# Transposing and evacuating the row norms early in the first block, and the PSUM handover around it

A Trainium2 kernel in raw Bass, reviewed for correctness before it was run.

## The reference

~~~python
import numpy as np
import jax
import jax.numpy as jnp
def _softmax(x, axis=-1):
    return jax.nn.softmax(x, axis=axis)
def _gelu(x):
    return jax.nn.gelu(x, approximate=True)
def _silu(x):
    return jax.nn.silu(x)
def _sigmoid(x):
    return jax.nn.sigmoid(x)
def _layernorm(x, axis=-1, eps=1e-05):
    m = jnp.mean(x, axis=axis, keepdims=True)
    v = jnp.var(x, axis=axis, keepdims=True)
    return (x - m) / jnp.sqrt(v + eps)
def _scatter_add(tgt, idx, src, axis=0):
    return tgt.at[idx].add(src)
def _segment_sum(src, seg, n):
    return jax.ops.segment_sum(src, seg, n)
kernel_name = 'mk_adj_resnorm_d2_adj_r2_215f1f'
def setup_inputs(seed: int=0):
    np.random.seed(seed)
    _w = jnp.asarray
    def _rec_inputs():
        import jax
        import jax.numpy as jnp
        _gk = jax.random.key(seed)
        x = -0.000929 + 1 * jax.random.normal(jax.random.fold_in(_gk, 1), (4096, 128), jnp.float32)
        _w = (1.0 + jnp.arange(4096, dtype=jnp.float32)) ** (-0.5)
        _w = _w / _w.mean()
        _pij = jnp.clip(0.000488281 * _w[:, None] * _w[None, :], 0.0, 1.0)
        _a = jax.random.uniform(jax.random.fold_in(_gk, 2), (4096, 4096)) < _pij
        _a = jnp.logical_or(_a, jnp.eye(4096, dtype=bool))
        _af = _a.astype(jnp.float32)
        adj = _af
        return (x, adj)
    x, adj = _rec_inputs()
    def _L0_gnn_setup():
        import jax, jax.numpy as jnp
        import numpy as np
        N = 4096
        D = 128
        EDGE_P = 0.005
        key = jax.random.key(seed)
        kx, ka, kb = jax.random.split(key, 3)
        x = jax.random.normal(kx, (N, D), dtype=jnp.float32)
        adj = (jax.random.uniform(ka, (N, N)) < EDGE_P).astype(jnp.float32)
        adj = jnp.maximum(adj, jnp.eye(N, dtype=jnp.float32))
        beta = jax.random.uniform(kb, (1,), dtype=jnp.float32)
        return {'x': x, 'adj': adj, 'beta': beta}
    _L0_gnn_all = _L0_gnn_setup()
    _L0_gnn_in = {k: v for k, v in _L0_gnn_all.items() if k in ('beta',)}
    del _L0_gnn_all
    def _L1_gnn_setup():
        import jax, jax.numpy as jnp
        import numpy as np
        N = 5000
        IN_C = 128
        OUT_C = 128
        key = jax.random.key(seed)
        k1, k2, k3 = jax.random.split(key, 3)
        x = jax.random.normal(k1, (N, IN_C), dtype=jnp.float32)
        edge_index = jax.random.uniform(k2, (N, N), dtype=jnp.float32)
        limit = float(np.sqrt(6.0 / (IN_C + OUT_C)))
        weight = jax.random.uniform(k3, (IN_C, OUT_C), dtype=jnp.float32, minval=-limit, maxval=limit)
        return {'x': x, 'edge_index': edge_index, 'weight': weight}
    _L1_gnn_all = _L1_gnn_setup()
    _L1_gnn_in = {k: v for k, v in _L1_gnn_all.items() if k in ('weight',)}
    del _L1_gnn_all
    return {'x': x, 'adj': adj, 'L0_gnn_beta': _L0_gnn_in['beta'], 'L1_gnn_weight': _L1_gnn_in['weight']}
def reference(x, adj, L0_gnn_beta, L1_gnn_weight):
    import jax
    import jax.numpy as jnp
    def _L0_gnn_ref(x, adj, beta):
        import jax, jax.numpy as jnp
        import numpy as np
        N = 4096
        D = 128
        EDGE_P = 0.005
        norm2 = jnp.linalg.norm(x, axis=1, keepdims=True)
        cos = beta[0] * (x @ x.T) / (norm2 @ norm2.T + 1e-07)
        masked = cos + (1.0 - adj) * -1000000000.0
        P = jax.nn.softmax(masked, axis=1)
        return P @ x
    def _L1_gnn_ref(x, edge_index, weight):
        import jax, jax.numpy as jnp
        import numpy as np
        N = 5000
        IN_C = 128
        OUT_C = 128
        support = jnp.matmul(x, weight)
        output = jnp.matmul(edge_index, support)
        return output
    x = _layernorm(x + _L0_gnn_ref(x, adj, L0_gnn_beta), axis=-1)
    x = _layernorm(x + _L1_gnn_ref(x, adj, L1_gnn_weight), axis=-1)
    return x
_drawn_inputs = setup_inputs
def setup_inputs(seed=0):
    import zlib
    import numpy as np
    out = dict(_drawn_inputs(seed))
    spreads = {}
    factors = {}
    for name, (base, spread) in spreads.items():
        noise = np.random.default_rng([zlib.crc32(name.encode()), seed]).standard_normal(out[name].shape)
        drawn = base * np.exp(spread * noise) if base else spread * noise
        out[name] = jnp.asarray(drawn.astype(out[name].dtype))
    for name, factor in factors.items():
        out[name] = (out[name] * factor).astype(out[name].dtype)
    return out
~~~

## The kernel before

This version failed with a data race:

~~~text
PsumBankConflict: PSUM bank conflict (core 0): Activation READ(psum) and the earlier PE WRITE(psum) both use PSUM bank 7, partitions 0-31, and nothing orders them: the earlier instruction is PE instruction #75 and engine Activation is only synchronized with PE instructions through #59. Two engines may not access one 2048-byte PSUM bank within the same 32-partition quadrant at the same time, reads included and whether or not their bytes overlap (here partitions 0-127 on PE and 0-31 on Activation): the bank is one single-ported RAM per partition and the hardware does not arbitrate. On trn2 the NEFF runs to completion and NRT reports TRAINIUM_NC_ERROR_TYPE_PSUM_COLLISION (NRT_EXEC_COMPLETED_WITH_ERR, code 1004), a colliding read can return corrupted data and a colliding Activation or DVE write is mostly dropped; measured for every pairing of a PE write, an Activation read or write and a DVE read or write in one block, clean across quadrants and across banks. Order the two with a semaphore wait, or put them on different banks. (neuron-cc's scheduler fences such pairs, in a pass concourse does not run; Tile serializes the accesses to each PSUM bank.)
Prior Instruction I-5539 :  PE Matmult out=[dt.float32@psum_set+3584:[[4096, 128], [1, 129]]] in=[dt.float16@xaug_set+257:[[8224, 128], [1, 129]], dt.float16@el_set+769:[[4096, 128], [2, 128]]] start_tensor_calc=False stop_tensor_calc=False tile_size=(128, 128) tile_position=(0, 0)  update:S[pv_done]++1
[cut]
~~~

Parts that the change does not touch are left out, as marked.

~~~python
from contextlib import ExitStack
import concourse.bass as bass
from concourse import mybir
F32 = mybir.dt.float32
F16 = mybir.dt.float16
U8 = mybir.dt.uint8
U16 = mybir.dt.uint16
F8 = mybir.dt.float8e4
I32 = mybir.dt.int32
ALU = mybir.AluOpType
ACT = mybir.ActivationFunctionType
AX = mybir.AxisListType
RMAX = bass.bass_isa.ReduceOp.max
P = 128
EPS_LN = 1e-5
EPS_COS = 1e-7
def resnorm_graph_kernel(nc, x, adj, beta, weight, x1_dram, x1p_dram, q_dram, adj8_dram, out):
    N, D = x.shape
    BI = 512
    NB = N // BI
    IT = BI // P
    NT = N // P
    NP = NT // 2
    NPAIR = NB * NP
    LAG = 3
    RING = 4
    XC = 2 * D + 1
    HB = BI // 2
    HT = IT // 2
    NC = 4
    CT = NT // NC
    MP = 4
    FIRST = [(0, 1), (1, 1), (2, 2)]
    EPRE = 2.0 ** 5
    ECAST = 2.0 ** 10
    LSC = 2.0 ** 11
    USC = 2.0 ** 15
    assert D == P and NP % RING == 0
    with ExitStack() as ctx:
        def sb(name, shape, dt):
            return ctx.enter_context(nc.sbuf_tensor(name, shape, dt))
        def sem(name):
            return ctx.enter_context(nc.semaphore(name))
# ... lines 44 to 46 left out
        E = sb("E", [P, RING, 2, BI], F32)
# ... lines 48 to 52 left out
        q_row = sb("q_row", [P, BI], F32)
        q_T = sb("q_T", [NT, P], F32)
        flag = sb("flag", [P, 1], I32)
        x1p = sb("x1p", [P, IT, 2, D], F16)
        w_sb = sb("w_sb", [P, D], F32)
        ident = sb("ident", [P, P], F32)
        n2 = sb("n2", [P, NT], F32)
        rn = sb("rn", [P, NT], F32)
# ... lines 61 to 88 left out
        psum = ctx.enter_context(nc.psum_tensor("psum", [P, 8, 512], F32))
        S = [psum[:, 2 * s:2 * s + 2, :] for s in range(2)]
        O = [psum[:, 4 + t, :] for t in range(IT)]
        BT = [psum[:, s, :] for s in range(2)]
        C = [psum[:, 2 + s, :] for s in range(2)]
# ... lines 94 to 103 left out
        consts = sem("consts")
        q_filled = sem("q_filled")
        q_moved = sem("q_moved")
        q_stored = sem("q_stored")
        q_row_in = sem("q_row_in")
# ... lines 109 to 115 left out
        rn_done = sem("rn_done")
        norms = sem("norms")
        ext_step = sem("ext_step")
        ext_turned = sem("ext_turned")
# ... lines 120 to 127 left out
        uT_filled = sem("uT_filled")
        uT_hi = sem("uT_hi")
        uT_lo = sem("uT_lo")
        s_filled = sem("s_filled")
        e_done = sem("e_done")
        masked = sem("masked")
        hi_done = sem("hi_done")
        lo_done = sem("lo_done")
        pv_done = sem("pv_done")
        o_lo_read = sem("o_lo_read")
        o_read = sem("o_read")
        chain = sem("chain")
        stats_done = sem("stats_done")
        rstd_done = sem("rstd_done")
        shift_done = sem("shift_done")
        x1_done = sem("x1_done")
        x1_stored = sem("x1_stored")
        x1_hi = sem("x1_hi")
        x1_split = sem("x1_split")
        x1p_stored = sem("x1p_stored")
        x1p_in = [sem(f"x1p_in{g}") for g in range(4)]
        agg_done = sem("agg_done")
        half_summed = sem("half_summed")
        last_rows = sem("last_rows")
        sum_moved = sem("sum_moved")
        c_done = sem("c_done")
        c_read = sem("c_read")
        x1_in = [sem(f"x1_in{b}") for b in range(2)]
        y_done = sem("y_done")
        y_half_stored = sem("y_half_stored")
        y_stored = [sem(f"y_stored{b}") for b in range(2)]
        x_c = x.rearrange("(c p a) d -> p c (a d)", p=P, a=2)
        x_v = x.rearrange("(b g p a) d -> b p g (a d)", p=P, g=HT, a=2)
        out_v = out.rearrange("(b g p a) d -> b p g (a d)", p=P, g=HT, a=2)
        x1_v = x1_dram.rearrange("(p b t) d -> b p t d", p=P, t=IT)
        x1p_v = x1p_dram.rearrange("(p b t) d -> b p t d", p=P, t=IT)
        x1p_l = x1p_dram.rearrange("(p t) d -> p t d", p=P)
        q_v = q_dram.rearrange("a (t p) -> (a t) p", p=P)
        adj_v = adj.rearrange("(b i) j -> b i j", i=BI)
        adj8_v = adj8_dram.rearrange("(b i) j -> b i j", i=BI)
        PW = N // MP
        def piece(v, b, c):
            return v[b, :, c * PW:(c + 1) * PW]
        def first_piece(v, f):
            c, n = FIRST[f]
            return v[0, :, c * 2 * P:(c + n) * 2 * P]
        def pieces_in(b, c):
            return 16 * (b if c == 0 else b + 1)
        def rows_in_twos(t):
            return t.rearrange("p (g a) d -> p g (a d)", a=2)
        block = ctx.enter_context(nc.Block())
        def last_block(b):
            return isinstance(b, int) and b == NB - 1
        def later(b):
            return not isinstance(b, int) or b > 0
        def x1_parts(b):
            return x1p_last if last_block(b) else x1p
        UG = NT // 4
        def u_bank(g):
            return 4 + g % 4
        def chunk(c):
            return slice(c * CT, (c + 1) * CT)
        def uT_out(part, g):
            return uT[:, part, g * 512:(g + 1) * 512].rearrange("q (c p a) -> q c a p", c=2, a=2)
        def uT_in(g):
            return psum[:, u_bank(g), :].rearrange("q (c a p) -> q c a p", c=2, a=2)
        q_turned = psum[0:NT, 7, 3 * P:4 * P]
        ext_turn = psum[0:NT, 2, 0:P]
        rows_turn = psum[:, 3, 0:NT]
        @block.sync
        def _(sp):
            for c in range(NC):
                half = slice(c * CT // 2, (c + 1) * CT // 2)
                sp.dma_start(rows_in_twos(xfull)[:, half, :], x_c[:, half, :]).then_inc(x_in[c], 16)
            sp.dma_start(rows_in_twos(xres[:, :, :]), x_v[0]).then_inc(xres_in, 16)
            def load_mask(b):
                if b == NB - 2:
                    sp.wait_ge(uT_filled, UG)
                if b == NB - 1:
                    sp.wait_ge(x_lo, NC)
                for c in range(MP):
                    if b == 0 and c == 0:
                        for f, (k, n) in enumerate(FIRST):
                            sp.wait_ge(first_cast[f], 16)
                            sp.dma_start_transpose(adjT[:, 0, k:k + n, :],
                                                   first_piece(adj8_v, f).bitcast(U16)).then_inc(first_in[f], 16)
                        continue
                    sp.wait_ge(piece_cast[c], pieces_in(b, c))
                    if pieces_in(b, c) > 16:
                        sp.wait_ge(piece_in[c], pieces_in(b - 1, c))
                    sp.dma_start_transpose(adjT[:, b, c * NP // MP:(c + 1) * NP // MP, :],
                                           piece(adj8_v, b, c).bitcast(U16)).then_inc(piece_in[c], 16)
            load_mask(0)
            sp.wait_ge(q_moved, 1)
            sp.dma_start(q_v, q_T[:, :]).then_inc(q_stored, 16)
            sp.wait_ge(q_stored, 16)
            def load_q_row(b):
                if b > 0:
                    sp.wait_ge(masked, NP * b)
                    sp.wait_ge(q_row_in, 16 * b)
                sp.dma_start(q_row[:, :], q_dram[0:1, b * BI:(b + 1) * BI].to_broadcast([P, BI])).then_inc(q_row_in, 16)
            def store_x1(b):
                sp.wait_ge(x1_done, b + 1)
                sp.dma_start(x1_v[b], x1[:, :, :]).then_inc(x1_stored, 16)
            def store_x1p(b):
                sp.wait_ge(x1_split, b + 1)
                sp.dma_start(x1p_v[b], x1p[:, :, :, :].rearrange("p t a d -> p t (a d)")).then_inc(x1p_stored, 16)
            def load_xres(b):
                sp.dma_start(rows_in_twos(xres[:, :, :]), x_v[b]).then_inc(xres_in, 16)
            load_q_row(0)
            load_mask(1)
            for b in range(1, NB):
                load_q_row(b)
                if b + 1 < NB:
                    load_mask(b + 1)
                store_x1(b - 1)
                load_xres(b)
                if b < NB - 1:
                    store_x1p(b - 1)
            sp.wait_ge(s_filled, NPAIR)
            sp.wait_ge(x1p_stored, 16 * (NB - 2))
            for g in range(3):
                s = slice(g * NT // 4, (g + 1) * NT // 4)
                sp.dma_start(x1p_all[:, s, :], x1p_l[:, s, :]).then_inc(x1p_in[g], 16)
            store_x1p(NB - 2)
            sp.wait_ge(x1p_stored, 16 * (NB - 1))
            s = slice(3 * NT // 4, NT - IT)
            sp.dma_start(x1p_all[:, s, :], x1p_l[:, s, :]).then_inc(x1p_in[3], 16)
            store_x1(NB - 1)
            sp.wait_ge(x1_stored, 16 * NB)
            def load_x1(r):
                sp.dma_start(stage[:, r % 2, :, 0:D], x1_v[r]).then_inc(x1_in[r % 2], 16)
            def y_rows(r, t):
# ... lines 261 to 279 left out
        def _(pool):
            nc.gpsimd.memset(ident[:, :], 0.0).then_inc(consts, 1)
            nc.gpsimd.memset(xaug[:, :, D:D + 1], 1.0).then_inc(consts, 1)
            nc.gpsimd.memset(half_pow[:, :], -0.5).then_inc(consts, 1)
            nc.gpsimd.memset(ext[:, :], 0.0).then_inc(consts, 1)
            pool.wait_ge(consts, 4)
            nc.gpsimd.affine_select(out=ident[:, :], in_=ident[:, :], compare_op=ALU.not_equal, fill=1.0,
                                    base=0, pattern=[[-1, P]], channel_multiplier=1).then_inc(consts, 1)
            def cast(k):
# ... lines 289 to 330 left out
        def _(act):
            act.dma_start(col(C_B), beta.rearrange("(a b) -> a b", a=1).to_broadcast([P, 1])).then_inc(beta_in, 16)
            act.dma_start(w_sb[:, :], weight).then_inc(w_in, 16)
            for c in range(1, NC):
                act.wait_ge(x_in[c], 16)
                for t in range(c * CT + CT // 2, (c + 1) * CT):
                    last = nc.scalar.activation(work[:, t, :], xfull[:, t, :], ACT.Square, accum_out=n2[:, t:t + 1])
                last.then_inc(squares_a, 1)
            def uT_hi_part(g):
                act.wait_ge(uT_filled, g + 1)
                nc.scalar.activation(uT_out(0, g), uT_in(g), ACT.Copy).then_inc(uT_hi, 1)
            for g in range(UG // 2):
                uT_hi_part(g)
            act.wait_ge(beta_ready, 2)
            act.wait_ge(flag_set, 1)
            small = act.value_load(flag[0:1, 0:1], min_val=0, max_val=1)
            def exp_pair(b, m):
                n = b * NP + m
                act.wait_ge(s_filled, n + 1)
                act.wait_ge(scaled, (n + 1) * small + 1)
                if later(b) or m >= RING:
                    act.wait_ge(lo_done, n - RING + 1)
                nc.scalar.activation(E[:, m % RING, :, :], S[m % 2], ACT.Exp,
                                     bias=col(C_BB), scale=col(C_BS)).then_inc(e_done, 1)
            def split_hi(b, m):
                n = b * NP + m
                act.wait_ge(masked, n + 1)
                if later(b) or m >= RING:
                    act.wait_ge(pv_done, n - RING + 1)
                nc.scalar.activation(eh[:, m % RING, :, :], E[:, m % RING, :, :], ACT.Copy,
                                     scale=ECAST).then_inc(hi_done, 1)
            def xaug_hi(c):
                act.wait_ge(xs_step, 5)
                nc.scalar.activation(xaug[:, chunk(c), 0:D], xfull[:, chunk(c), :], ACT.Copy,
                                     scale=col(C_XS)).then_inc(x_hi, 1)
            def read_out(b):
                act.wait_ge(pv_done, (b + 1) * NP)
                if later(b):
                    act.wait_ge(o_read, b)
                for half in range(2):
                    nc.scalar.activation(o_lo[:, half * HT:(half + 1) * HT, :],
                                         psum[:, 4 + half * HT:4 + (half + 1) * HT, D:XC],
                                         ACT.Copy).then_inc(o_lo_read, 1)
            def normalise(b, ts):
                if 0 in ts:
                    act.wait_ge(shift_done, b + 1)
                    if later(b):
                        act.wait_ge(x1_stored, 16 * b)
                        act.wait_ge(x1_split, b)
                for t in ts:
                    last = nc.scalar.activation(x1[:, t, :], h[:, t, :], ACT.Identity, bias=shift[:, t:t + 1],
                                                scale=rstd[:, t:t + 1])
                if IT - 1 in ts:
                    last.then_inc(x1_done, 1)
            def split_x1_hi(b):
                act.wait_ge(x1_done, b + 1)
                if later(b) and not last_block(b):
                    act.wait_ge(x1p_stored, 16 * b)
                nc.scalar.activation(x1_parts(b)[:, :, 0, :], x1[:, :, :], ACT.Copy).then_inc(x1_hi, 1)
            for m in range(NP):
                exp_pair(0, m)
                if m % 2 == 0 and m < 2 * NC:
                    xaug_hi(m // 2)
                if m in (1, 2):
                    uT_hi_part(UG // 2 + 2 * m - 2)
                    uT_hi_part(UG // 2 + 2 * m - 1)
                if m > 0:
                    split_hi(0, m - 1)
                if m == LAG:
                    act.wait_ge(q_filled, 1)
                    nc.scalar.activation(q_T[:, :], q_turned, ACT.Copy).then_inc(q_moved, 1)
            for b in range(1, NB):
                for m in range(NP):
                    if m == LAG:
                        read_out(b - 1)
                    exp_pair(b, m)
                    split_hi(b, m - 1)
                    if m in (11, 12, 13, 14):
                        normalise(b - 1, [m - 11])
                    if m == 15:
                        split_x1_hi(b - 1)
            split_hi(NB, -1)
            read_out(NB - 1)
            normalise(NB - 1, range(IT))
            act.wait_ge(s_filled, NPAIR)
            split_x1_hi(NB - 1)
            for r in range(NB - 1):
                act.wait_ge(agg_done, r + 1)
                if r > 1:
                    act.wait_ge(c_done, r - 1)
                nc.scalar.activation(sumT[:, r % 2, :], BT[r % 2], ACT.Copy).then_inc(sum_moved, 1)
            act.wait_ge(c_done, NB - 2)
            for half in range(2):
                act.wait_ge(half_summed, half + 1)
                nc.scalar.activation(sumT[:, 1, half * HB:(half + 1) * HB], BT_half[half][:, 0:HB],
                                     ACT.Copy).then_inc(sum_moved, 1)
        @block.vector
        def _(dve):
            dve.wait_ge(beta_in, 16)
            nc.vector.tensor_scalar_mul(col(C_BS), col(C_B), 1.0 / (USC * USC)).then_inc(beta_ready, 1)
            nc.vector.tensor_scalar(col(C_BB), col(C_B), -1.0, col(C_B), ALU.mult, ALU.min).then_inc(beta_ready, 1)
            def sum_squares(c):
                dve.wait_ge(x_in[c], 16)
                for t in range(c * CT, c * CT + (CT if c == 0 else CT // 2)):
                    last = nc.vector.tensor_tensor_reduce(out=work[:, t, :], in0=xfull[:, t, :], in1=xfull[:, t, :],
                                                          scale=1.0, scalar=0.0, op0=ALU.mult, op1=ALU.add,
                                                          accum_out=n2[:, t:t + 1])
                last.then_inc(squares_v, 1)
            def clamp(c):
                dve.wait_ge(squares_v, c + 1)
                if c > 0:
                    dve.wait_ge(squares_a, c)
                nc.vector.tensor_scalar_max(n2[:, chunk(c)], n2[:, chunk(c)], 1e-36).then_inc(n2_done, 1)
            def unit_rows(c):
                dve.wait_ge(rn_done, c + 1)
                nc.vector.scalar_tensor_tensor(out=work[:, chunk(c), :], in0=xfull[:, chunk(c), :], scalar=USC,
                                               in1=rn[:, chunk(c)].unsqueeze(2).to_broadcast([P, CT, D]),
                                               op0=ALU.mult, op1=ALU.mult).then_inc(u_done, 1)
            def uT_lo_part(g):
                dve.wait_ge(uT_hi, g + 1)
                nc.vector.tensor_tensor(uT_out(1, g), uT_in(g), uT_out(0, g), ALU.subtract).then_inc(uT_lo, 1)
            def partition_extremes():
                dve.wait_ge(n2_done, NC)
                dve.wait_ge(consts, 5)
                nc.vector.tensor_scalar_mul(neg[:, :], n2[:, :], -1.0).then_inc(ext_step, 1)
                nc.vector.reduce_max(ext[:, 0:1], n2[:, :], AX.X).then_inc(ext_step, 1)
                dve.wait_ge(ext_step, 1)
                nc.vector.reduce_max(ext[:, 1:2], neg[:, :], AX.X).then_inc(ext_step, 1)
            def extremes():
                dve.wait_ge(ext_turned, 1)
                nc.vector.reduce_max(ext_all[:, :], ext_turn, AX.X).then_inc(ext_step, 1)
                dve.wait_ge(ext_step, 4)
                nc.vector.tensor_copy(ext_rows[:, :], ext_all[:, :].to_broadcast([NT, P])).then_inc(ext_spread, 1)
            def scales():
                dve.wait_ge(rows_turned, 1)
                nc.vector.tensor_copy(sc[:, C_G0:C_G1 + 1], rows_turn[:, 0:2]).then_inc(maxima, 1)
                dve.wait_ge(maxima, 1)
                nc.vector.tensor_scalar(flag[:, :], col(C_G1), -2.0, None, ALU.is_gt).then_inc(flag_set, 1)
                px = col(C_PX).bitcast(I32)
                nc.vector.tensor_scalar(px, col(C_G0).bitcast(I32), 0x7F800000, 1, ALU.bitwise_and,
                                        ALU.logical_shift_right).then_inc(xs_step, 1)
                dve.wait_ge(xs_step, 1)
                nc.vector.tensor_scalar(px, px, float(127 << 22), None, ALU.add).then_inc(xs_step, 1)
                dve.wait_ge(flag_set, 1)
                nc.vector.tensor_copy(col(C_T2), flag[:, :]).then_inc(scaled, 1)
                dve.wait_ge(xs_step, 2)
                nc.vector.tensor_scalar(px, px, 0x7F800000, None, ALU.bitwise_and).then_inc(xs_step, 1)
                dve.wait_ge(xs_step, 3)
                nc.vector.tensor_scalar_mul(col(C_XI), col(C_PX), 2.0 ** -14).then_inc(xs_step, 1)
                dve.wait_ge(xs_step, 4)
                nc.vector.reciprocal(col(C_XS), col(C_XI)).then_inc(xs_step, 1)
            sum_squares(0)
            clamp(0)
            sum_squares(1)
            clamp(1)
            sum_squares(2)
            unit_rows(0)
            clamp(2)
            sum_squares(3)
            clamp(3)
            partition_extremes()
            unit_rows(1)
            extremes()
            uT_lo_part(0)
            scales()
            uT_lo_part(1)
            unit_rows(2)
            uT_lo_part(2)
            small = dve.value_load(flag[0:1, 0:1], min_val=0, max_val=1)
            uT_lo_part(3)
            unit_rows(3)
            dve.wait_ge(rn_done, NC)
            nc.vector.reciprocal(q[:, :], rn[:, :]).then_inc(norms, 1)
            def add_small_term(b, m):
                n = b * NP + m
                dve.wait_ge(s_filled, n + 1)
                dve.wait_ge(q_row_in, 16 * (b + 1))
                if later(b) or m >= RING:
                    dve.wait_ge(lo_done, n - RING + 1)
                for a in range(2):
                    num, den = E[:, m % RING, a, 0:HB], E[:, m % RING, a, HB:BI]
                    for half in range(2):
                        base = 16 * n + 8 * a + 4 * half
                        part = slice(half * HB, (half + 1) * HB)
                        rows = q_row[:, part].rearrange("q (r p) -> q p r", r=2)
                        nc.vector.tensor_scalar_mul(num.rearrange("q (p r) -> q p r", r=2), rows,
                                                    q[:, 2 * m + a:2 * m + a + 1]).then_inc(fix, 1)
                        dve.wait_ge(fix, base + 1)
                        nc.vector.tensor_scalar_add(den, num, EPS_COS).then_inc(fix, 1)
                        dve.wait_ge(fix, base + 2)
                        nc.vector.reciprocal(den, den).then_inc(fix, 1)
                        dve.wait_ge(fix, base + 3)
                        nc.vector.tensor_tensor(num, num, den, ALU.mult).then_inc(fix, 1)
                        dve.wait_ge(fix, base + 4)
                        s = S[m % 2][:, a, part]
                        done = nc.vector.tensor_tensor(s, s, num, ALU.mult)
                        if half == 0:
                            done.then_inc(half_scaled, 1)
                            dve.wait_ge(half_scaled, 2 * n + a + 1)
                        elif a == 1:
                            done.then_inc(scaled, 1)
            def mask_pair(b, m):
                n = b * NP + m
                dve.wait_ge(e_done, n + 1)
                if not later(b) and m < 3:
                    dve.wait_ge(first_in[m], 16)
                elif m == 0:
                    dve.wait_ge(piece_in[0], 16 * b)
                elif m % (NP // MP) == 0:
                    dve.wait_ge(piece_in[m // (NP // MP)], 16 * (b + 1))
                e = E[:, m % RING, :, :]
                nc.vector.scalar_tensor_tensor(out=e, in0=e, scalar=EPRE, in1=mask_bytes(b, m), op0=ALU.mult,
                                               op1=ALU.min).then_inc(masked, 1)
            def split_lo(b, m):
                n = b * NP + m
                dve.wait_ge(hi_done, n + 1)
                s = m % RING
                nc.vector.scalar_tensor_tensor(out=el[:, s, :, :], in0=E[:, s, :, :], scalar=ECAST, in1=eh[:, s, :, :],
                                               op0=ALU.mult, op1=ALU.subtract).then_inc(lo_done, 1)
            def moments(src, o, ts, base):
                for t in ts:
                    last = nc.vector.bn_stats(stats[:, o + t, :], src(t))
                if IT - 1 in ts:
                    last.then_inc(chain, 1)
            def combine(o, base, n=IT, order=chain):
                dve.wait_ge(order, base + 1)
                s_ = slice(o, o + n)
                nc.vector.tensor_tensor(tmp[:, 0, s_], stats[:, s_, 1], stats[:, s_, 4], ALU.add)
                nc.vector.tensor_tensor(tmp[:, 1, s_], stats[:, s_, 1], stats[:, s_, 4], ALU.subtract)
                nc.vector.tensor_tensor(tmp[:, 2, s_], stats[:, s_, 2], stats[:, s_, 5], ALU.add).then_inc(order, 1)
            def scale_eps(scale):
                return EPS_LN * scale if scale < 1.0 else EPS_LN * LSC * LSC
            def mean_var(o, base, n=IT, order=chain, scale=1.0):
                s_ = slice(o, o + n)
                dve.wait_ge(order, base + 2)
                nc.vector.tensor_scalar(tmp[:, 2, s_], tmp[:, 2, s_], scale / D, scale_eps(scale), ALU.mult, ALU.add)
                nc.vector.scalar_tensor_tensor(out=tmp[:, 1, s_], in0=tmp[:, 1, s_], scalar=0.25 * scale,
                                               in1=tmp[:, 1, s_], op0=ALU.mult, op1=ALU.mult)
                nc.vector.tensor_scalar_mul(mean[:, s_], tmp[:, 0, s_], 0.5).then_inc(order, 1)
            def variance(o, base, n=IT, order=chain):
# ... lines 571 to 573 left out
            def read_out(b):
                if later(b):
                    dve.wait_ge(x1_done, b)
                for half in range(2):
                    t = slice(half * HT, (half + 1) * HT)
                    dve.wait_ge(o_lo_read, 2 * b + half + 1)
                    last = nc.vector.tensor_tensor(h[:, t, :], psum[:, 4 + half * HT:4 + (half + 1) * HT, 0:D],
                                                   o_lo[:, t, 1:D + 1], ALU.add)
                last.then_inc(o_read, 1)
# ... lines 583 to 611 left out
            def layer(tiny):
# ... lines 613 to 623 left out
                def block_of_rows(b):
                    for m in range(NP):
                        if m == LAG:
                            read_out(b - 1)
                        if tiny:
# ... lines 629 to 688 left out
            for half in range(2):
# ... lines 690 to 701 left out
                variance(IT + half * HT, base + 1, HT, last_rows)
                dve.wait_ge(rstd_done, 2 * NB + half)
                normalise_rows(1, ts)
        @block.tensor
        def _(pe):
            pe.wait_ge(consts, 5)
            def turn_unit_rows(g):
                pe.wait_ge(u_done, g * 4 // CT + 1)
                if g > 3:
                    pe.wait_ge(uT_lo, g - 3)
                for t in range(4):
                    last = nc.tensor.transpose(psum[:, u_bank(g), t * P:(t + 1) * P], work[:, 4 * g + t, :], ident[:, :])
                last.then_inc(uT_filled, 1)
            turn_unit_rows(0)
            turn_unit_rows(1)
            pe.wait_ge(ext_step, 3)
            nc.tensor.transpose(ext_turn, ext[:, :], ident[:, :]).then_inc(ext_turned, 1)
            turn_unit_rows(2)
            pe.wait_ge(ext_spread, 1)
            nc.tensor.transpose(rows_turn, ext_rows[:, :], ident[0:NT, 0:NT]).then_inc(rows_turned, 1)
            turn_unit_rows(3)
            def scores(b, m):
                n = b * NP + m
                if later(b) or m >= 2:
                    pe.wait_ge(e_done, n - 1)
                i = b * BI
                hi, li = uT[:, 0, bass.ds(i, BI)], uT[:, 1, bass.ds(i, BI)]
                for a in range(2):
                    cols = slice(2 * P * m + a, 2 * P * (m + 1), 2)
                    o = S[m % 2][:, a, :]
                    hj, lj = uT[:, 0, cols], uT[:, 1, cols]
                    nc.tensor.matmul(o, hj, hi, start=True, stop=False)
                    nc.tensor.matmul(o, hj, li, start=False, stop=False)
                    last = nc.tensor.matmul(o, lj, hi, start=False, stop=True)
                last.then_inc(s_filled, 1)
            def weigh(n, m):
                pe.wait_ge(lo_done, n + 1)
                s = m % RING
                for a in range(2):
                    j = 2 * m + a
                    for t in range(IT):
                        cols = slice(t // 2 * HB + t % 2, (t // 2 + 1) * HB, 2)
                        start, stop = j == 0, j == NT - 1
                        def hi():
                            return nc.tensor.matmul(O[t][:, 0:XC], eh[:, s, a, cols], xaug[:, j, :],
                                                    start=start, stop=stop)
                        def lo():
                            return nc.tensor.matmul(O[t][:, 0:D + 1], el[:, s, a, cols], xaug[:, j, 0:D + 1],
                                                    start=False, stop=False)
                        if stop:
                            lo()
                            last = hi()
                        else:
                            hi()
                            last = lo()
                last.then_inc(pv_done, 1)
            def weigh_lagged(b, m):
                weigh(b * NP + m - LAG, (m - LAG) % NP)
            for m in range(NP):
                if m // 2 < UG:
                    pe.wait_ge(uT_lo, m // 2 + 1)
                if m == 1:
                    pe.wait_ge(maxima, 1)
                scores(0, m)
                if m in (1, 2):
                    turn_unit_rows(UG // 2 + 2 * m - 2)
                    turn_unit_rows(UG // 2 + 2 * m - 1)
                if m == LAG:
                    pe.wait_ge(uT_lo, UG)
                    pe.wait_ge(norms, 1)
                    nc.tensor.transpose(q_turned, q[:, :], ident[:, :]).then_inc(q_filled, 1)
                if m >= LAG:
                    if (m - LAG) % (CT // 2) == 0:
                        pe.wait_ge(x_lo, (m - LAG) // (CT // 2) + 1)
                    weigh_lagged(0, m)
            pe.wait_ge(w_in, 16)
            with pe.Fori(1, NB) as b:
                for m in range(NP):
                    scores(b, m)
                    if m == LAG:
                        pe.wait_ge(o_read, b)
                    weigh_lagged(b, m)
            for m in range(LAG):
                weigh_lagged(NB, m)
            def aggregate(r, tiles, out, cols=slice(0, BI)):
                for j in tiles:
                    for part in range(2):
                        last = nc.tensor.matmul(out, x1p_all[:, j, part * D:(part + 1) * D], adj_cols(r, j, cols),
                                                start=j == 0 and part == 0, stop=j == NT - 1 and part == 1)
                return last
            def weights(r, out, ts, n):
                pe.wait_ge(sum_moved, n)
                if r > 1:
                    pe.wait_ge(c_read, r - 1)
                for k, t in enumerate(ts):
                    cols = slice(t // 2 * HB + t % 2, (t // 2 + 1) * HB, 2)
                    last = nc.tensor.matmul(out[:, k * P:(k + 1) * P], sumT[:, r % 2, cols], w_sb[:, :],
                                            start=True, stop=True)
                last.then_inc(c_done, 1)
            pe.wait_ge(e_done, NPAIR)
            for c in range(MP):
                pe.wait_ge(piece_in[c], 16 * NB)
            for g in range(4):
                pe.wait_ge(x1p_in[g], 16)
                aggregate(0, range(g * NT // 4, min((g + 1) * NT // 4, NT - IT)), BT[0])
            aggregate(1, range(0, NT - IT), BT[1])
            pe.wait_ge(x1_split, NB)
            aggregate(0, range(NT - IT, NT), BT[0]).then_inc(agg_done, 1)
            aggregate(1, range(NT - IT, NT), BT[1]).then_inc(agg_done, 1)
            for r in range(2, NB - 1):
                weights(r - 2, C[r % 2], range(IT), r - 1)
                aggregate(r, range(0, NT), BT[r % 2]).then_inc(agg_done, 1)
            r = NB - 1
            weights(r - 2, C[r % 2], range(IT), r - 1)
            aggregate(r, range(0, NT // 4), BT_half[0][:, 0:HB], slice(0, HB))
            weights(r - 1, C[(r - 1) % 2], range(IT), r)
            aggregate(r, range(NT // 4, NT), BT_half[0][:, 0:HB], slice(0, HB)).then_inc(half_summed, 1)
            pe.wait_ge(o_read, NB)
            aggregate(r, range(0, NT // 2), BT_half[1][:, 0:HB], slice(HB, BI))
            weights(r, C_half[0], range(0, HT), NB)
            aggregate(r, range(NT // 2, NT), BT_half[1][:, 0:HB], slice(HB, BI)).then_inc(half_summed, 1)
            weights(r, C_half[1], range(HT, IT), NB + 1)
def kernel(x, adj, L0_gnn_beta, L1_gnn_weight):
    import numpy as np
    import concourse.bacc as bacc
    from concourse.bass_utils import run_bass_kernel_spmd
    nc = bacc.Bacc("TRN2", target_bir_lowering=False, num_devices=1)
    N, D = x.shape
    arrays = {"in_x": x, "in_adj": adj, "in_beta": L0_gnn_beta, "in_weight": L1_gnn_weight}
    arrays = {k: np.ascontiguousarray(v) for k, v in arrays.items()}
    aps = [nc.dram_tensor(k, v.shape, mybir.dt.from_np(v.dtype), kind="ExternalInput").ap() for k, v in arrays.items()]
    x1_dram = nc.dram_tensor("x1_rows", (N, D), F32).ap()
    x1p_dram = nc.dram_tensor("x1_parts", (N, 2 * D), F16).ap()
    q_dram = nc.dram_tensor("norms", (1, N), F32).ap()
    adj8_dram = nc.dram_tensor("adj_bytes", (N, N), F8).ap()
    out = nc.dram_tensor("out", (N, D), F32, kind="ExternalOutput").ap()
    resnorm_graph_kernel(nc, *aps, x1_dram, x1p_dram, q_dram, adj8_dram, out)
    return run_bass_kernel_spmd(nc, [arrays], core_ids=[0]).results[0]["out"]
~~~

## The change

The row norms `q` are transposed through PSUM so that they can be stored to DRAM as one row. The change transposes them right after the first score pair, while bank 7 is free between two groups of unit rows. VectorE now copies them out, and TensorE waits on `q_moved` before it writes bank 7 again. The norms then leave PSUM before the weighted accumulation takes banks 4 to 7, and ScalarE loses a copy from its exp stream.

~~~diff
--- before.py
+++ after.py
@@ -190,9 +190,9 @@
         def uT_out(part, g):
             return uT[:, part, g * 512:(g + 1) * 512].rearrange("q (c p a) -> q c a p", c=2, a=2)
         def uT_in(g):
             return psum[:, u_bank(g), :].rearrange("q (c a p) -> q c a p", c=2, a=2)
-        q_turned = psum[0:NT, 7, 3 * P:4 * P]
+        q_turned = psum[0:NT, 7, 0:P]
         ext_turn = psum[0:NT, 2, 0:P]
         rows_turn = psum[:, 3, 0:NT]
         @block.sync
         def _(sp):
@@ -395,11 +395,8 @@
                     uT_hi_part(UG // 2 + 2 * m - 2)
                     uT_hi_part(UG // 2 + 2 * m - 1)
                 if m > 0:
                     split_hi(0, m - 1)
-                if m == LAG:
-                    act.wait_ge(q_filled, 1)
-                    nc.scalar.activation(q_T[:, :], q_turned, ACT.Copy).then_inc(q_moved, 1)
             for b in range(1, NB):
                 for m in range(NP):
                     if m == LAG:
                         read_out(b - 1)
@@ -497,11 +494,13 @@
             unit_rows(2)
             uT_lo_part(2)
             small = dve.value_load(flag[0:1, 0:1], min_val=0, max_val=1)
             uT_lo_part(3)
-            unit_rows(3)
             dve.wait_ge(rn_done, NC)
             nc.vector.reciprocal(q[:, :], rn[:, :]).then_inc(norms, 1)
+            unit_rows(3)
+            dve.wait_ge(q_filled, 1)
+            nc.vector.tensor_copy(q_T[:, :], q_turned).then_inc(q_moved, 1)
             def add_small_term(b, m):
                 n = b * NP + m
                 dve.wait_ge(s_filled, n + 1)
                 dve.wait_ge(q_row_in, 16 * (b + 1))
@@ -764,13 +763,17 @@
                     pe.wait_ge(maxima, 1)
                 scores(0, m)
                 if m in (1, 2):
                     turn_unit_rows(UG // 2 + 2 * m - 2)
+                    if m == 2:
+                        pe.wait_ge(q_moved, 1)
                     turn_unit_rows(UG // 2 + 2 * m - 1)
+                if m == 0:
+                    pe.wait_ge(norms, 1)
+                    pe.wait_ge(uT_lo, 4)
+                    nc.tensor.transpose(q_turned, q[:, :], ident[:, :]).then_inc(q_filled, 1)
                 if m == LAG:
                     pe.wait_ge(uT_lo, UG)
-                    pe.wait_ge(norms, 1)
-                    nc.tensor.transpose(q_turned, q[:, :], ident[:, :]).then_inc(q_filled, 1)
                 if m >= LAG:
                     if (m - LAG) % (CT // 2) == 0:
                         pe.wait_ge(x_lo, (m - LAG) // (CT // 2) + 1)
                     weigh_lagged(0, m)
~~~

## The check

The check is the build for the chip, then a run in the instruction-level simulator with its race detector on. The run must end, and the outputs must be finite and agree with the reference within bounds. The ways it can end:

A. it passes
B. a data race: two accesses to the same memory (SBUF, PSUM or DRAM) that nothing orders, a PSUM bank conflict among them
C. a semaphore race: a wait that different increments can meet, or an increment or clear that is not ordered with a wait and can change what the wait sees
D. deadlock or hang: instructions wait on each other for ever, whether the build finds the cycle, the simulator stops, or the run times out
E. NaN or inf turns up in an output or on the way
F. wrong values: finite, but they differ from the reference by more than the check allows
G. a read of memory that was never written or still holds another tile's data, or an access out of bounds
H. the build refuses the kernel: no space, an operand or instruction that the hardware rules do not allow, or a check of the builder such as low-precision accumulation
I. the chip stops the program with an error

## The review, before the run

Constants: NB=8, NP=16, NPAIR=128, UG=8, MP=4, LAG=3, RING=4. `u_bank(g)` is 4+g%4, so groups 3 and 7 share bank 7.

**Bank 7, the changed part.**
- TensorE writes group 3. ScalarE reads it in `uT_hi_part(3)`, then VectorE in `uT_lo_part(3)`, which waits `uT_hi >= 4`. The new `pe.wait_ge(uT_lo, 4)` therefore covers both readers.
- TensorE then writes `q_turned`, and VectorE reads it behind `dve.wait_ge(q_filled, 1)`.
- Group 7 is `UG // 2 + 2*2 - 1`. It is written at m=2, after `pe.wait_ge(q_moved, 1)`.
- ScalarE reads group 7 only after `uT_filled >= 8`. The accumulation into `O[3]` starts after `pe.wait_ge(uT_lo, UG)`.
- The Trainium skill's "PSUM — Partial Sum Buffer" asks for ordering per bank and quadrant, and every pair here has it. The reported conflict is gone.

**A cycle through the new waits.**
- TensorE waits `norms` after `scores(0, 0)`, which needs only `uT_lo >= 1`.
- VectorE signals `norms` after `uT_lo_part(3)` and `rn_done >= 4`, neither of which needs later TensorE work.
- VectorE then waits `q_filled`, with all of TensorE's needs already met. No cycle.

**The other users of q.** `sp.wait_ge(q_moved, 1)` still sees exactly one increment. Shapes [32,128] and dtype F32 agree on both sides. The copy is exact.

**Other banks, safe.**
- S alternates banks 0-1 and 2-3 behind `e_done >= n-1`.
- `ext_turn` and `rows_turn` are released by `maxima`.
- `read_out` is ordered by `pv_done`, `o_lo_read` and `o_read`. VectorE reads banks 4-5 while ScalarE reads 6-7.

**Rings, safe.** `E` is guarded by `lo_done`. `eh` is guarded by `pv_done`, and `el` follows from `hi_done`.

**Mask semaphores, counted over the whole run.** The earlier failure stopped in block 0, so that run did not exercise the tail.
- `load_mask` runs once for each b from 0 to 7.
- For `b == 0 and c == 0` it issues three transposes that increment `first_in[f]` and then does `continue`. `piece_in[0]` gets nothing for block 0.
- It therefore gets 16 for each of b=1..7, which is 112 in total. `piece_in[1..3]` reach 128.
- Three other lines use this count. `pieces_in` returns `16 * (b if c == 0 else b + 1)`. `mask_pair` waits `piece_in[0], 16 * b`. The throttle `if pieces_in(b, c) > 16` skips b=1 for c=0.
- Before the aggregation TensorE runs `for c in range(MP): pe.wait_ge(piece_in[c], 16 * NB)`. For c=0 that asks for 128 and the count stops at 112.

No visible line adds the missing 16. If an omitted declaration aliased a `first_in` entry to `piece_in[0]`, `mask_pair`'s `16 * b` would be met by the previous block's load, so an alias contradicts the design. The omitted Pool code could not supply it by a plain DMA transpose, because those are issued only from SP or ACT.

The consequence is that TensorE stops after the last `weigh_lagged`. `agg_done` is never raised, so ScalarE stops at `act.wait_ge(agg_done, 1)`. The second layer gets no results and nothing can be stored to `out`. The right bound would be `pieces_in(NB - 1, c)`.

**Numerics.** For `q`, the engine and time of the copy, the time of the reciprocal, and the time and PSUM columns of the transpose change. The first layer's arithmetic is untouched.

**Least trusted place.** The `piece_in[c], 16 * NB` wait in front of `aggregate(0, ...)`. The omitted VectorE and Pool lines leave some room for an earlier race.

Chances: A 8%, B 6%, C 2%, D 79%, E 1%, F 2%, G 1%, H 1%, I 0%.

Forecast: D

## The result

The version deadlocked.

~~~text
DeadlockException: Deadlock detected!
simulate(): machine quiescent with 16 timeline(s) still parked — deadlock:
  core 0 I-1959: parked on SemWait { wait: SyncWait { sync_type: semaphore, id: 169, ant_name: Some("agg_done"), wait_mode: sem_ge_imm, wait_value: Some(1), wait_reg: None }, receive_overhead_ns: 8 }
  core 0 I-1961: parked on DeviceAcquire { device: Engine { engine: Activation, component: WAIT_STAGE }, role: OTHER, parts: DeviceParts { mask: 65535, mode: 0 } }
  core 0 I-1963: parked on DeviceAcquire { device: Engine { engine: Activation, component: WAIT_STAGE }, role: OTHER, parts: DeviceParts { mask: 65535, mode: 0 } }
  core 0 I-227: parked on SemWait { wait: SyncWait { sync_type: semaphore, id: 177, ant_name: Some("y_done"), wait_mode: sem_ge_imm, wait_value: Some(1), wait_reg: None }, receive_overhead_ns: 0 }
  core 0 I-381: parked on SemWait { wait: SyncWait { sync_type: semaphore, id: 157, ant_name: Some("stats_done"), wait_mode: sem_ge_imm, wait_value: Some(9), wait_reg: None }, receive_overhead_ns: 35 }
  core 0 I-383: parked on DeviceAcquire { device: Engine { engine: Pool, component: WAIT_STAGE }, role: OTHER, parts: DeviceParts { mask: 65535, mode: 0 } }
  core 0 I-385: parked on DeviceAcquire { device: Engine { engine: Pool, component: WAIT_STAGE }, role: OTHER, parts: DeviceParts { mask: 65535, mode: 0 } }
  core 0 I-387: parked on DeviceAcquire { device: Engine { engine: Pool, component: WAIT_STAGE }, role: OTHER, parts: DeviceParts { mask: 65535, mode: 0 } }
  core 0 I-389: parked on DeviceAcquire { device: Engine { engine: Pool, component: WAIT_STAGE }, role: OTHER, parts: DeviceParts { mask: 65535, mode: 0 } }
  core 0 I-391: parked on DeviceAcquire { device: Engine { engine: Pool, component: WAIT_STAGE }, role: OTHER, parts: DeviceParts { mask: 65535, mode: 0 } }
  core 0 I-393: parked on DeviceAcquire { device: Engine { engine: Pool, component: WAIT_STAGE }, role: OTHER, parts: DeviceParts { mask: 65535, mode: 0 } }
  core 0 I-395: parked on DeviceAcquire { device: Engine { engine: Pool, component: WAIT_STAGE }, role: OTHER, parts: DeviceParts { mask: 65535, mode: 0 } }
  core 0 I-397: parked on DeviceAcquire { device: Engine { engine: Pool, component: WAIT_STAGE }, role: OTHER, parts: DeviceParts { mask: 65535, mode: 0 } }
  core 0 I-5235: parked on SemWait { wait: SyncWait { sync_type: semaphore, id: 173, ant_name: Some("c_done"), wait_mode: sem_ge_imm, wait_value: Some(1), wait_reg: None }, receive_overhead_ns: 11 }
[cut]
~~~

## The repair

A later version passed the same check. Against the failing version:

~~~diff
--- before.py
+++ after.py
@@ -797,19 +797,19 @@
                 if r > 1:
                     pe.wait_ge(c_read, r - 1)
                 for k, t in enumerate(ts):
                     cols = slice(t // 2 * HB + t % 2, (t // 2 + 1) * HB, 2)
                     last = nc.tensor.matmul(out[:, k * P:(k + 1) * P], sumT[:, r % 2, cols], w_sb[:, :],
                                             start=True, stop=True)
                 last.then_inc(c_done, 1)
             pe.wait_ge(e_done, NPAIR)
             for c in range(MP):
-                pe.wait_ge(piece_in[c], 16 * NB)
+                pe.wait_ge(piece_in[c], pieces_in(NB - 1, c))
             for g in range(4):
                 pe.wait_ge(x1p_in[g], 16)
                 aggregate(0, range(g * NT // 4, min((g + 1) * NT // 4, NT - IT)), BT[0])
             aggregate(1, range(0, NT - IT), BT[1])
             pe.wait_ge(x1_split, NB)
             aggregate(0, range(NT - IT, NT), BT[0]).then_inc(agg_done, 1)
             aggregate(1, range(NT - IT, NT), BT[1]).then_inc(agg_done, 1)
             for r in range(2, NB - 1):
                 weights(r - 2, C[r % 2], range(IT), r - 1)
~~~

## Why

**The fault.** The lines that deadlock are outside the change, in the tail of TensorE's program:

`for c in range(MP): pe.wait_ge(piece_in[c], 16 * NB)`

With NB = 8, this asks every `piece_in[c]` for 128.

**The count.** The visible producer of `piece_in` is `load_mask` on the sync queue. It runs once for each b from 0 to 7 and handles four pieces per trip.
- For c = 1, 2 and 3, all eight trips end in `.then_inc(piece_in[c], 16)`, which gives 128.
- For c = 0, trip b = 0 takes the branch `if b == 0 and c == 0:`. It issues three shorter transposes that increment `first_in[f]`, then runs `continue`.
- `piece_in[0]` therefore gets 16 from each of b = 1 to 7, which is 112. The wait for 128 is 16 short for ever.

Other lines already use this rule. `pieces_in` returns `16 * (b if c == 0 else b + 1)`, and `mask_pair` waits `piece_in[0], 16 * b`.

**From the wait to the message.** In TensorE's code the `piece_in` loop comes after `pe.wait_ge(e_done, NPAIR)` and before every `aggregate` and `weights` call. Those calls hold the only visible increments of `agg_done` and `c_done`.
- ScalarE's first wait on `agg_done` is at r = 0 and asks for 1. The tool prints that wait as parked, with more ScalarE instructions queued behind it.
- Another parked instruction waits for `c_done` to reach 1. Its first increment is in `weights(0, ...)`, after the first two `agg_done` increments in TensorE's code.
- The waits on `y_done >= 1` and `stats_done >= 9` fit the same picture: the second layer never delivers. Their own code is among the lines left out.

The sync queue does not look like the holder. The parked wait on `y_done` has no counterpart in its visible code, which ends after all `load_mask` calls. If that wait is the sync queue's, no further mask transpose was due. The list is cut, and TensorE's own parked wait is not in the printed part.

**The repair.** The only changed line is `pe.wait_ge(piece_in[c], pieces_in(NB - 1, c))`. It asks for 112 when c = 0 and 128 otherwise. The later version passed, so this line decides the cause. A wait for 128 hung and a wait for 112 passed, so the count ended at 112 or more but below 128.

This is a cure. 112 is the full total for c = 0, so the wait still covers every transpose counted there. The three first transposes of block 0 are ordered by another path. VectorE waits `first_in[m]` before its mask operation, `masked` leads to `hi_done` and then `lo_done`, and TensorE waits `lo_done` in `weigh`.

**What the change did.** The moved norm transpose, the copy on VectorE and the waits on `q_moved`, `norms` and `uT_lo` have no part in the deadlock and stay unchanged in the repair. The earlier version contained the same 128 wait, but its run stopped at the bank conflict on bank 7. That report is gone and the run got far enough to meet the older fault.

**Not settled.** The cut list leaves TensorE's parked instruction unseen. Which engine holds the `c_done` wait is not shown either.

## On a chip

A chip would hang as well: the semaphore would stop at 112, and TensorE would wait for 128 until the run times out. This rests on the counts in the code and on the Trainium skill's "Debugging Trainium Hangs", which lists unsatisfiable semaphore waits as a cause of hangs; it was not run on a chip.

## The review in hindsight

The review was right and named the line, the count and the bound that the repair uses. The deciding step was to count `piece_in` over the whole run, because "The earlier failure stopped in block 0, so that run did not exercise the tail." It then set `16 * NB` against the `continue` in `load_mask` and against three other lines that already allowed for the missing 16.

It also closed the changed area first, with an owner and a wait for each use of bank 7, and did not stop there.

One gap is small. The review did not show why the shorter wait of 112 would still order block 0's first transposes before `aggregate` reads the mask. That ordering exists through `first_in`, `masked`, `hi_done` and `lo_done`, and it matters for calling the bound right.

## What to carry to other kernels

When a failure stops a run early, every wait after that point is untested by that run, so a fix for that failure calls for counting the rest of the program as well. For each semaphore, sum the increments over all trips, with every `continue` and special first trip included, and compare the total with the largest wait. Where a helper such as `pieces_in` already holds an uneven count, look for waits on the same semaphore that write the number out by hand.
